# A change to a kernel

A Trainium2 kernel in raw Bass. Each change is traced through the code before it is run; then its result is given, and at the end why.

## The inputs

From the reference program:

~~~python
kernel_name = 'mk_sandwich_d1_jaxref_r4_3d54b5'
_drawn_inputs = setup_inputs
def setup_inputs(seed: int=0):
    np.random.seed(seed)
    _w = jnp.asarray
    def _L0_attn_setup():
        import jax, jax.numpy as jnp
        import numpy as np
        D_M = 256
        D_K = 256
        D_V = 256
        key = jax.random.key(seed)
        k1, k2, k3 = jax.random.split(key, 3)
        t = jax.random.normal(k1, (4, 512, D_M), dtype=jnp.float32)
        W_qkv = jax.random.normal(k2, (2 * D_K + D_V, D_M), dtype=jnp.float32) * (1.0 / np.sqrt(D_M))
        b_qkv = jax.random.normal(k3, (2 * D_K + D_V,), dtype=jnp.float32) * 0.01
        return {'t': t, 'W_qkv': W_qkv, 'b_qkv': b_qkv}
    _L0_attn_in = _L0_attn_setup()
    def _L0_ffn_setup():
        import jax, jax.numpy as jnp
        import numpy as np
        DIM = 256
        HIDDEN = 768
        SCALE = 1.0 / 127.0
        def _dequant(w_int, dtype):
            return w_int.astype(dtype) * jnp.asarray(SCALE, dtype)
        key = jax.random.key(seed)
        k_x, k_g, k_u, k_d = jax.random.split(key, 4)
        x = jax.random.normal(k_x, (4, 512, DIM), dtype=jnp.float32)
        w_gate = jax.random.randint(k_g, (HIDDEN, DIM), -127, 128, dtype=jnp.int32)
        w_up = jax.random.randint(k_u, (HIDDEN, DIM), -127, 128, dtype=jnp.int32)
        w_down = jax.random.randint(k_d, (DIM, HIDDEN), -127, 128, dtype=jnp.int32)
        return {'x': x, 'w_gate': w_gate, 'w_up': w_up, 'w_down': w_down}
    _L0_ffn_in = _L0_ffn_setup()
    _d = {'L0_attn_t': _L0_attn_in['t'], 'L0_attn_W_qkv': _L0_attn_in['W_qkv'], 'L0_attn_b_qkv': _L0_attn_in['b_qkv'], 'L0_ffn_w_gate': _L0_ffn_in['w_gate'], 'L0_ffn_w_up': _L0_ffn_in['w_up'], 'L0_ffn_w_down': _L0_ffn_in['w_down']}
    _x0 = _d['L0_attn_t']
    _d['L0_attn_t'] = jax.random.normal(jax.random.fold_in(jax.random.key(seed), 1), (16, 1024, 256), dtype=_x0.dtype)
    del _x0
    return _d
def setup_inputs(seed=0):
    import zlib
    import numpy as np
    out = dict(_drawn_inputs(seed))
    spreads = {}
    factors = {}
    for name, (base, spread) in spreads.items():
        noise = np.random.default_rng([zlib.crc32(name.encode()), seed]).standard_normal(out[name].shape)
        drawn = base * np.exp(spread * noise) if base else spread * noise
        out[name] = jnp.asarray(drawn.astype(out[name].dtype))
    for name, factor in factors.items():
        out[name] = (out[name] * factor).astype(out[name].dtype)
    return out
~~~

## The kernel

This version passes the check below. Parts that the changes do not touch are left out, as marked.

~~~python
import concourse.bass as bass
from concourse import mybir
from contextlib import ExitStack
import math
B, N, D, F = 16, 1024, 256, 768
NT = N // 128
NC = F // 128
EPS = 1e-5
SCALE = 1.0 / 127.0
XS = 2.0 ** 11
LNP = 15.0 * math.log(2.0)
OS = 2.0 ** -25
ZS = 2.0 ** -20
PL_ON_VECTOR = (1, 4)
HL_ON_VECTOR = (2, 5)
XN_ON_POOL = ((1, 1), (2, 1))
class Lane:
    def __init__(self, engine, known=None):
        self.engine = engine
        self.known = dict(known or {})
        self.told = {}
    def wait_ge(self, sem, value):
        if value > self.known.get(sem.name, 0):
            self.engine.wait_ge(sem, value)
            self.known[sem.name] = value
    def tick(self, sem):
        self.told[sem.name] = self.told.get(sem.name, 0) + 1
        return self.told[sem.name]
def sandwich(nc, x_d, wqkv_d, b_d, wg_d, wu_d, wd_d, out_d):
    f32 = mybir.dt.float32
    f16 = mybir.dt.float16
    i32 = mybir.dt.int32
    ALU = mybir.AluOpType
    ACT = mybir.ActivationFunctionType
    AX = mybir.AxisListType
    ctx = ExitStack()
    with ctx:
        def sb(name, shape, dt=f32):
            return ctx.enter_context(nc.sbuf_tensor(name, shape, dt))
        def two(name, shape, dt=f16, n=2):
            return [sb(f"{name}{i}", shape, dt) for i in range(n)]
        X = two("X", [128, 4, D], f32, 4)
        xs = sb("xs", [128, NT, D])
        xh, xl = two("xh", [128, NT, D]), two("xl", [128, NT, D])
        xTh, xTl = two("xTh", [128, NT, 2, 128]), two("xTl", [128, NT, 2, 128])
        zTh, zTl = sb("zTh", [128, 2, N], f16), sb("zTl", [128, 2, N], f16)
        zw = sb("zw", [128, 2, 512])
        P = sb("P", [128, 2, N])
        Ph, Pl = sb("Ph", [128, 3, N], f16), sb("Pl", [128, 3, N], f16)
        PTh, PTl = two("PTh", [128, NT, 512]), two("PTl", [128, NT, 512])
# ... lines 51 to 57 left out
        Ah, Al = sb("Ah", [128, 2, D], f16), sb("Al", [128, 2, D], f16)
# ... lines 59 to 63 left out
        bq = sb("bq", [128, 2])
# ... lines 65 to 67 left out
        ident = sb("ident", [128, 128])
        flag = sb("flag", [1, 4], i32)
        am = sb("am", [128, 9])
        ax = sb("ax", [1, 6])
        pw = sb("pw", [1, 16])
        sc1 = sb("sc1", [128, 6])
        sc2 = sb("sc2", [128, 6])
# ... lines 75 to 78 left out
        st1, mv1, rs1 = sb("st1", [128, NT, 6]), sb("mv1", [128, NT, 2]), sb("rs1", [128, NT])
        st2, mv2, rs2 = sb("st2", [128, 4, 6]), sb("mv2", [128, 4, 2]), sb("rs2", [128, 4])
        st3, mv3, rs3 = sb("st3", [128, 4, 6]), sb("mv3", [128, 4, 2]), sb("rs3", [128, 4])
        nb1, nb3 = sb("nb1", [128, NT]), sb("nb3", [128, 4])
# ... lines 83 to 85 left out
        ps = ctx.enter_context(nc.psum_tensor("S", [128, 8, 512], f32))
        TB = [ps[:, 4 + k, :] for k in range(2)]
        OB = [ps[:, 6 + k, :] for k in range(2)]
        def sem(name):
            return ctx.enter_context(nc.semaphore(name))
        def sems(name, n):
            return [sem(f"{name}{i}") for i in range(n)]
        bias_in, wqkv_in = sem("bias_in"), sem("wqkv_in")
        ffn_in = sems("ffn_in", 3)
        v_turned, ffn_turned = sem("v_turned"), sems("ffn_turned", 3)
        xs_in, x_turned, X_in = sems("xs_in", 2), sems("x_turned", 2), sems("X_in", 4)
        p_turned, y_turned, stored = sems("p_turned", 3), sem("y_turned"), sems("stored", 4)
        bq_ready, bv_ready, c_ready, A_ready = sem("bq_ready"), sem("bv_ready"), sem("c_ready"), sem("A_ready")
        max_turned, powers_out = sem("max_turned"), sem("powers_out")
        z_done, S_done, Y_done = sem("z_done"), sem("S_done"), sem("Y_done")
        pv_done, dn_done = sems("pv_done", 4), sems("dn_done", 2)
        gate_done, up_done = sem("gate_done"), sem("up_done")
        w_hi = sem("w_hi")
        xn_done, xh_done, zh_done, exp_done, ph_done = (sem(n) for n in ("xn_done", "xh_done", "zh_done", "exp_done", "ph_done"))
# ... lines 105 to 107 left out
        v_step, w_lo = sem("v_step"), sem("w_lo")
        bq_copied, max_ready, pw_ready = sem("bq_copied"), sem("max_ready"), sem("pw_ready")
        sA_ready, attn_scaled, bias_ready, eps2_ready = sem("sA_ready"), sem("attn_scaled"), sem("bias_ready"), sem("eps2_ready")
        ffn_scaled, sc2_ready, flag_ready = sem("ffn_scaled"), sem("sc2_ready"), sem("flag_ready")
        st_done, xst_done, yst_done, x1st_done, dst_done = (sem(n) for n in ("st_done", "xst_done", "yst_done", "x1st_done", "dst_done"))
        xl0_done, zw_done, zl0_done = sem("xl0_done"), sem("zw_done"), sem("zl0_done")
        max_done, nmx_done, pl_vector, rinv_done = sem("max_done"), sem("nmx_done"), sem("pl_vector"), sem("rinv_done")
        ol_done = sems("ol_done", 2)
        y_done, x1_done, hmul_done, hl_vector = sem("y_done"), sem("x1_done"), sem("hmul_done"), sem("hl_vector")
        ft_done, dst_pair = sems("ft_done", 2), sems("dst_pair", 2)
        const_done, g_step = sem("const_done"), sem("g_step")
        nb1_done, xn_pool, xl_done, zl_done, pl_done = (sem(n) for n in ("nb1_done", "xn_pool", "xl_done", "zl_done", "pl_done"))
        rs2_done, c2_done, nb3_done, yl_done, hl_done = (sem(n) for n in ("rs2_done", "c2_done", "nb3_done", "yl_done", "hl_done"))
        rs4_done, c4_done = sems("rs4_done", 2), sems("c4_done", 2)
        def flat(t):
            return t[:, :, :].rearrange("p a b -> p (a b)")
        def half_words(t, n):
            return flat(t).bitcast(f16)[:, 0:n]
        def cols(bank, n=128):
            return bank.rearrange("p (a b) -> p a b", b=n)
        wq_s = flat(hTh[0]).bitcast(f32).rearrange("p (c d) -> p c d", d=D)
        raw = [flat(t).bitcast(i32) for t in (hTl[0], hTh[1], hTl[1])]
        b1 = flat(ft)[0:1, 0:3 * D]
        pa = ps[:, 0:2, 0:D]
        pb_, pc_ = OB[0], OB[1]
        sA, sC, sS, sV, eps2, iV_ = (sc1[:, n:n + 1] for n in range(6))
        fv = half_words(yn, 1024)
        stage = ((half_words(X[0], 1536), half_words(X[1], 1536)), (half_words(X[2], 1536), half_words(X[3], 1536)),
                 (half_words(hf, 3072)[:, 0:1536], half_words(hf, 3072)[:, 1536:3072]))
        def on_vector(i, chosen):
            return sum(c < i for c in chosen)
# ... lines 139 to 152 left out
        def xn_wait(e, b, g):
            if (b, g) in XN_ON_POOL:
                e.wait_ge(xn_pool, 4 * XN_ON_POOL.index((b, g)) + 4)
            else:
                e.wait_ge(xn_done, 4 * (2 * b + g + 1 - sum(k < (b, g) for k in XN_ON_POOL)))
        def xl_wait(e, b, g):
            if b == 0:
                e.wait_ge(xl0_done, g + 1)
            elif b > 0:
                e.wait_ge(xl_done, 2 * b + g - 1)
        def zl_wait(e, b, g, dj):
            if b == 0:
                e.wait_ge(zl0_done, 2 * g + dj + 1)
            elif b > 0:
                e.wait_ge(zl_done, 4 * (b - 1) + 2 * g + dj + 1)
        def pv_wait(e, b, g):
            e.wait_ge(pv_done[1], 2 * b + g + 1)
            e.wait_ge(pv_done[3], 2 * b + g + 1)
        def load_x(s, b, g):
            xl_wait(s, b - 1, g)
            s.engine.dma_start(xs[:, 4 * g:4 * g + 4, :],
                               x_d[b, :, :].rearrange("(p t) d -> p t d", t=NT)[:, 4 * g:4 * g + 4, :]).then_inc(xs_in[g], 16)
        def turn_x(s, b, g, low):
            k, gs = b % 2, slice(4 * g, 4 * g + 4)
            src, dst = ((xh, xTh), (xl, xTl))[low]
            if low:
                xl_wait(s, b, g)
            else:
                s.wait_ge(xh_done, 2 * b + g + 1)
            s.wait_ge(S_done, 16 * (b - 1))
            s.engine.dma_start_transpose(dst[k][:, gs, :, :].rearrange("p t d n -> p (t d) n"),
                                         src[k][:, gs, :].rearrange("p t d -> p (t d)")).then_inc(x_turned[g], 16)
        def reload(s, b, g):
            k = (2 * b + g) % 4
            s.wait_ge(stored[k], 32 * (b // 2))
            if b < 2:
                s.wait_ge(ffn_turned[b], 32)
            s.engine.dma_start(X[k][:, :, :], x_d[b, :, :].rearrange("(p t) d -> p t d", t=NT)[:, 4 * g:4 * g + 4, :]
                               ).then_inc(X_in[k], 16)
# ... lines 192 to 212 left out
        def load_ffn(s, n):
            dram = (wg_d, wu_d, wd_d)[n]
            s.engine.dma_start(raw[n].rearrange("p (c d) -> p c d", d=dram.shape[1]),
                               dram.rearrange("(c p) d -> p c d", p=128)).then_inc(ffn_in[n], 16)
        def turn_v(s, low):
            s.wait_ge(w_lo if low else w_hi, 2)
            s.engine.dma_start_transpose((Vl if low else Vh)[:, :, :, :].rearrange("p a b n -> p (a b) n"),
                                         fv[:, 512 * low:512 * low + 512]).then_inc(v_turned, 16)
# ... lines 221 to 225 left out
        def constants(p):
            p.engine.memset(ident[:, :], 0.0).then_inc(g_step, 1)
            p.wait_ge(g_step, p.tick(g_step))
            p.engine.affine_select(out=ident[:, :], in_=ident[:, :], compare_op=ALU.not_equal, fill=1.0, base=0,
                                   pattern=[[-1, 128]], channel_multiplier=1).then_inc(const_done, 1)
            p.engine.memset(one1[:, :], 1.0).then_inc(const_done, 1)
            p.engine.memset(mhalf[:, :], -0.5).then_inc(const_done, 1)
        def inv_std(p, rs, var, eps, mul=None):
            p.engine.tensor_scalar(rs, var, scalar1=eps, scalar2=mul, op0=ALU.add,
                                   **({} if mul is None else {"op1": ALU.mult})).then_inc(g_step, 1)
            p.wait_ge(g_step, p.tick(g_step))
            p.wait_ge(const_done, 3)
            return p.engine.tensor_tensor(out=rs, in0=rs, in1=mhalf[:, 0:rs.shape[1]], op=ALU.pow)
        def neg_mean(p, nb, mean, rs):
            p.engine.tensor_tensor(out=nb, in0=mean, in1=rs, op=ALU.mult).then_inc(g_step, 1)
            p.wait_ge(g_step, p.tick(g_step))
            return p.engine.tensor_scalar(nb, nb, scalar1=-1.0, scalar2=None, op0=ALU.mult)
        def x_norm(p, b, g):
            gs = slice(4 * g, 4 * g + 4)
            p.wait_ge(xst_done, 4 * (2 * b + g + 1))
            if b:
                xn_wait(p, b - 1, g)
            inv_std(p, rs1[:, gs], mv1[:, gs, 1], EPS, XS ** -2).then_inc(g_step, 1)
            p.wait_ge(g_step, p.tick(g_step))
            neg_mean(p, nb1[:, gs], mv1[:, gs, 0], rs1[:, gs]).then_inc(nb1_done, 1)
        def x_hat_pool(p, b, g):
            p.wait_ge(nb1_done, 2 * b + g + 1)
            for t in range(4 * g, 4 * g + 4):
                p.engine.tensor_scalar(xs[:, t, :], xs[:, t, :], scalar1=rs1[:, t:t + 1], scalar2=nb1[:, t:t + 1],
                                       op0=ALU.mult, op1=ALU.add).then_inc(xn_pool, 1)
        def x_low(p, b, g):
            k, gs = b % 2, slice(4 * g, 4 * g + 4)
            p.wait_ge(xh_done, 2 * b + g + 1)
            xn_wait(p, b, g)
            pv_wait(p, b - 2, 1)
            p.engine.tensor_tensor(out=xl[k][:, gs, :], in0=xs[:, gs, :], in1=xh[k][:, gs, :], op=ALU.subtract
                                   ).then_inc(xl_done if b else xl0_done, 1)
        def z_low(p, b, g):
            p.wait_ge(S_done, 16 * (b - 1) + 8 * (g + 1))
            for dj in range(2):
                p.wait_ge(zw_done, 4 * b + 2 * g + dj + 1)
                p.wait_ge(zh_done, 4 * b + 2 * g + dj + 1)
                p.engine.tensor_tensor(out=zTl[:, dj, g * 512:(g + 1) * 512], in0=zw[:, dj, :],
                                       in1=zTh[:, dj, g * 512:(g + 1) * 512], op=ALU.subtract
                                       ).then_inc(zl_done if b else zl0_done, 1)
        def p_low(p, b, i):
            m = 8 * b + i
            p.wait_ge(exp_done, m + 1)
            p.wait_ge(ph_done, m + 1)
            p.wait_ge(p_turned[m % 3], 32 * (m // 3))
            p.engine.tensor_tensor(out=Pl[:, m % 3, :], in0=P[:, m % 2, :], in1=Ph[:, m % 3, :], op=ALU.subtract
                                   ).then_inc(pl_vector if i in PL_ON_VECTOR else pl_done, 1)
# ... lines 278 to 321 left out
                                   ).then_inc(c4_done[pair], 1)
        def load_weights(a):
            a.engine.dma_start(b1, b_d.rearrange("(a n) -> a n", a=1)).then_inc(bias_in, 16)
            a.engine.dma_start(wq_s, wqkv_d.rearrange("(c p) d -> p c d", p=128)).then_inc(wqkv_in, 16)
        def A_high(a):
            a.wait_ge(sA_ready, 1)
            a.engine.activation(Ah[:, :, :], pa, ACT.Copy, scale=sA).then_inc(w_hi, 1)
        def V_high(a):
            a.wait_ge(wqkv_in, 16)
            a.wait_ge(attn_scaled, 5)
            a.engine.activation(fv[:, 0:512], wq_s[:, 4:6, :], ACT.Copy, scale=sV).then_inc(w_hi, 1)
        def ffn_high(a, n):
            a.wait_ge(ffn_scaled, 6)
            a.wait_ge(ffn_in[n], 16)
            a.engine.activation(stage[n][0], raw[n], ACT.Copy, scale=sc2[:, n:n + 1]).then_inc(w_hi, 1)
        def x_hat(a, b, g):
            a.wait_ge(nb1_done, 2 * b + g + 1)
            for t in range(4 * g, 4 * g + 4):
                a.engine.activation(xs[:, t, :], xs[:, t, :], ACT.Identity, bias=nb1[:, t:t + 1], scale=rs1[:, t:t + 1]
                                    ).then_inc(xn_done, 1)
        def x_high(a, b, g):
            gs = slice(4 * g, 4 * g + 4)
            xn_wait(a, b, g)
            pv_wait(a, b - 2, 1)
            a.engine.activation(xh[b % 2][:, gs, :], xs[:, gs, :], ACT.Copy).then_inc(xh_done, 1)
        def z_high(a, b, g, bank):
            a.wait_ge(bias_ready, 1)
            a.wait_ge(S_done, 16 * (b - 1) + 8 * (g + 1))
            for dj in range(2):
                a.wait_ge(z_done, 4 * b + 2 * g + dj + 1)
                a.engine.activation(zTh[:, dj, g * 512:(g + 1) * 512], ps[:, bank + dj, :], ACT.Identity,
                                    bias=cb[:, dj:dj + 1], scale=ZS).then_inc(zh_done, 1)
# ... lines 354 to 404 left out
        def scaled(v, dst, src, k):
            return v.engine.tensor_scalar(dst, src, scalar1=k, scalar2=None, op0=ALU.mult)
        def abs_max(v, n, src):
            return v.engine.tensor_reduce(am[:, n:n + 1], src, axis=AX.XY if len(src.shape) == 3 else AX.X, op=ALU.max,
                                          apply_absolute_value=True)
        def copy_bq(v):
            v.wait_ge(bq_ready, 1)
            v.engine.tensor_copy(bq[:, :], pb_[:, 0:2]).then_inc(bq_copied, 1)
        def V_max(v):
            v.wait_ge(wqkv_in, 16)
            abs_max(v, 1, wq_s[:, 4:6, :]).then_inc(max_ready, 1)
        def c_max(v):
            v.wait_ge(c_ready, 1)
            v.wait_ge(bv_ready, 1)
            abs_max(v, 5, pc_[:, 0:2]).then_inc(v_step, 1)
            v.wait_ge(v_step, v.tick(v_step))
            scaled(v, am[:, 5:6], am[:, 5:6], 2.0 ** -10).then_inc(v_step, 1)
            v.tick(v_step)
        def A_max(v):
            v.wait_ge(A_ready, 1)
            abs_max(v, 0, pa).then_inc(v_step, 1)
            v.wait_ge(v_step, v.tick(v_step))
            v.engine.tensor_tensor(out=am[:, 0:1], in0=am[:, 0:1], in1=am[:, 5:6], op=ALU.max).then_inc(max_ready, 1)
        def powers(v, c0, c1, bank, floor, turn):
            n = c1 - c0
            up, down_ = pw[0:1, 2 * c0:2 * c0 + n], pw[0:1, 2 * c0 + n:2 * c0 + 2 * n]
            v.wait_ge(max_turned, turn)
            v.engine.tensor_reduce(ax[0:1, c0:c1], bank[0:1, 0:n * 128].rearrange("p (a n) -> p a n", n=128),
                                   axis=AX.X, op=ALU.max).then_inc(v_step, 1)
            v.wait_ge(v_step, v.tick(v_step))
            v.engine.tensor_scalar(ax[0:1, c0:c1], ax[0:1, c0:c1], scalar1=floor, scalar2=None, op0=ALU.max).then_inc(v_step, 1)
            v.wait_ge(v_step, v.tick(v_step))
            v.engine.tensor_scalar(up.bitcast(i32), ax[0:1, c0:c1].bitcast(i32), scalar1=0x7F800000, scalar2=None,
                                   op0=ALU.bitwise_and).then_inc(v_step, 1)
            v.wait_ge(v_step, v.tick(v_step))
            v.engine.reciprocal(down_, up).then_inc(pw_ready, 1)
        def scale_A(v):
            v.wait_ge(powers_out, 1)
            scaled(v, sA, pb_[:, 386:387], 2.0 ** 14).then_inc(sA_ready, 1)
        def A_low(v):
            v.wait_ge(sA_ready, 1)
            v.wait_ge(w_hi, 1)
            v.engine.scalar_tensor_tensor(out=Al[:, :, :], in0=pa, scalar=sA, in1=Ah[:, :, :], op0=ALU.mult, op1=ALU.subtract
                                          ).then_inc(w_lo, 1)
        def attention_scales(v):
            pA, pV, iA, iV = (pb_[:, 384 + i:385 + i] for i in range(4))
            for dst, src, k in ((sC, iA, 2.0 ** 5), (sS, pA, 2.0 ** -20), (sV, iV, 2.0 ** 14), (iV_, iV, 1.0),
                                (eps2, iV, EPS ** 0.5)):
                scaled(v, dst, src, k).then_inc(attn_scaled, 1)
            v.wait_ge(attn_scaled, 5)
            scaled(v, cb[:, :], pc_[:, 0:2], sC).then_inc(v_step, 1)
            v.tick(v_step)
            v.engine.tensor_tensor(out=eps2, in0=eps2, in1=eps2, op=ALU.mult).then_inc(eps2_ready, 1)
            scaled(v, bvb[:, :], pc_[:, 256:512], iV_).then_inc(bias_ready, 1)
        def V_low(v):
            v.wait_ge(w_hi, 2)
            v.engine.scalar_tensor_tensor(out=fv[:, 512:1024], in0=wq_s[:, 4:6, :], scalar=sV, in1=fv[:, 0:512],
                                          op0=ALU.mult, op1=ALU.subtract).then_inc(w_lo, 1)
        def ffn_max(v, n):
            v.wait_ge(ffn_in[n], 16)
            abs_max(v, 2 + n, raw[n]).then_inc(max_ready, 1)
        def ffn_scales(v):
            v.wait_ge(powers_out, 2)
            pG, pU, pD, iG, iU, iD = (OB[1][:, 384 + i:385 + i] for i in range(6))
            for dst, src, k in ((sc2[:, 0:1], iG, 2.0 ** 6), (sc2[:, 1:2], iU, 2.0 ** 6), (sc2[:, 2:3], iD, 2.0 ** 6),
                                (sc2[:, 3:4], pG, SCALE * 2.0 ** -17), (sc2[:, 4:5], iG, 2.0 ** -13),
                                (sc2[:, 5:6], iG, 2.0 ** 10 * EPS ** 0.5 / (SCALE * SCALE))):
                scaled(v, dst, src, k).then_inc(ffn_scaled, 1)
            v.wait_ge(ffn_scaled, 6)
            v.engine.tensor_reduce(ax[0:1, 5:6], ax[0:1, 2:5], axis=AX.X, op=ALU.max).then_inc(v_step, 1)
            v.wait_ge(v_step, v.tick(v_step))
            v.engine.tensor_scalar(flag[0:1, 0:1], ax[0:1, 5:6], scalar1=2.0 ** 11, scalar2=None, op0=ALU.is_gt
                                   ).then_inc(flag_ready, 1)
            for n in (1, 2):
                v.engine.scalar_tensor_tensor(out=sc2[:, 5:6], in0=sc2[:, 5:6], scalar=2.0 ** -6, in1=sc2[:, n:n + 1],
                                              op0=ALU.mult, op1=ALU.mult).then_inc(v_step, 1)
                v.wait_ge(v_step, v.tick(v_step))
            v.engine.tensor_tensor(out=sc2[:, 5:6], in0=sc2[:, 5:6], in1=sc2[:, 5:6], op=ALU.mult).then_inc(sc2_ready, 1)
        def ffn_low(v, n):
            v.wait_ge(w_hi, 3 + n)
            v.engine.scalar_tensor_tensor(out=stage[n][1], in0=raw[n], scalar=sc2[:, n:n + 1], in1=stage[n][0],
                                          op0=ALU.mult, op1=ALU.subtract).then_inc(w_lo, 1)
        def x_stats(v, b, g):
            ts = range(4 * g, 4 * g + 4)
            v.wait_ge(xs_in[g], 16 * (b + 1))
            v.wait_ge(nb1_done, 2 * (b - 1) + g + 1)
            for t in ts:
                v.engine.bn_stats(st1[:, t, :], xs[:, t, :]).then_inc(st_done, 1)
            first = [v.tick(st_done) for t in ts]
            for t, n in zip(ts, first):
                v.wait_ge(st_done, n)
                v.engine.bn_aggr(mv1[:, t, :], st1[:, t, :]).then_inc(xst_done, 1)
        def z_float(v, b, g, bank):
            for dj in range(2):
                v.wait_ge(zh_done, 4 * b + 2 * g + dj + 1)
                v.wait_ge(z_done, 4 * b + 2 * g + dj + 1)
                zl_wait(v, b if g else b - 1, 1 - g, dj)
                v.engine.tensor_scalar(zw[:, dj, :], ps[:, bank + dj, :], scalar1=ZS, scalar2=cb[:, dj:dj + 1],
                                       op0=ALU.mult, op1=ALU.add).then_inc(zw_done, 1)
        def row_max(v, b, i, bank):
            c, m = i % 4, 8 * b + i
            v.wait_ge(S_done, 2 * m + 2)
            v.wait_ge(nmx_done, m - 3)
            v.engine.tensor_reduce(mxs[:, c:c + 1], ps[:, bank:bank + 2, :].rearrange("p a n -> p (a n)"), axis=AX.X, op=ALU.max,
                                   negate=True).then_inc(max_done, 1)
            v.wait_ge(max_done, m + 1)
            v.wait_ge(exp_done, m - 3)
            v.engine.tensor_scalar(nmx[:, c:c + 1], mxs[:, c:c + 1], scalar1=sS, scalar2=LNP, op0=ALU.mult, op1=ALU.add
                                   ).then_inc(nmx_done, 1)
        def row_inverse(v, b, g):
            v.wait_ge(exp_done, 8 * b + 4 * g + 4)
            v.wait_ge(y_done, 8 * (b - 2) + 4 * g + 4)
            v.engine.reciprocal(rinv[:, b % 2, 4 * g:4 * g + 4], rsum[:, b % 2, 4 * g:4 * g + 4]).then_inc(rinv_done, 1)
# ... lines 518 to 524 left out
        def y_tile(t):
            return TB[t // 2][:, (t % 2) * 256:(t % 2) * 256 + 256]
# ... lines 527 to 568 left out
        def d_tile(t):
            return TB[t // 2][:, (t % 2) * 256:(t % 2) * 256 + 256]
# ... lines 571 to 589 left out
        def passes(t, out, terms, start=True, stop=True):
            for i, (s, m) in enumerate(terms):
                done = t.engine.matmul(out, s, m, start=(start and i == 0), stop=(stop and i == len(terms) - 1))
            return done
        def pairs(*operands):
            return [term for sh, sl, mh, ml in operands for term in ((sh, mh), (sh, ml), (sl, mh))]
        def biases(t):
            t.wait_ge(bias_in, 16)
            t.wait_ge(const_done, 3)
            for c in range(2):
                done = t.engine.matmul(pb_[:, c:c + 1], b1[0:1, c * 128:(c + 1) * 128], one1[0:1, 0:1], start=True, stop=True)
            done.then_inc(bq_ready, 1)
            t.engine.matmul(pc_[:, 256:512], one1[0:1, :], b1[0:1, 2 * D:3 * D], start=True, stop=True).then_inc(bv_ready, 1)
        def keep_busy(t, n, sem, value):
            t.wait_ge(sem, value)
            words = ident[:, :].bitcast(f16)
            for _ in range(n):
                t.engine.matmul(ps[:, 5, 0:256], words[:, 0:128], words[:, :], start=True, stop=True)
        def c_product(t):
            t.wait_ge(wqkv_in, 16)
            t.wait_ge(bq_copied, 1)
            for dj in range(2):
                for c in range(2):
                    done = t.engine.matmul(pc_[:, dj:dj + 1], wq_s[:, 2 + c, dj * 128:(dj + 1) * 128], bq[:, c:c + 1],
                                           start=(c == 0), stop=(c == 1))
            done.then_inc(c_ready, 1)
        def A_product(t):
            for di in range(2):
                for c in range(2):
                    done = t.engine.matmul(pa[:, di, :], wq_s[:, c, di * 128:(di + 1) * 128], wq_s[:, 2 + c, :],
                                           start=(c == 0), stop=(c == 1))
            done.then_inc(A_ready, 1)
        def turn_max(t, c0, c1, bank, ready, free=None):
            t.wait_ge(max_ready, ready)
            if free:
                t.wait_ge(*free)
            for c in range(c0, c1):
                done = t.engine.matmul(bank[0:1, (c - c0) * 128:(c - c0 + 1) * 128], am[:, c:c + 1], ident[:, :],
                                       start=True, stop=True)
            done.then_inc(max_turned, 1)
        def spread_powers(t, c0, c1, bank, turn):
            n = c1 - c0
            t.wait_ge(pw_ready, turn)
            t.engine.matmul(bank[:, 384:384 + 2 * n], one1[0:1, :], pw[0:1, 2 * c0:2 * c0 + 2 * n], start=True, stop=True
                            ).then_inc(powers_out, 1)
        def project_z(t, b, g, bank, free0, free1):
            k = b % 2
            t.wait_ge(w_hi, 1)
            t.wait_ge(w_lo, 1)
            t.wait_ge(x_turned[g], 32 * (b + 1))
            for dj, free in enumerate((free0, free1)):
                if free:
                    t.wait_ge(*free)
                js = slice(dj * 128, (dj + 1) * 128)
                passes(t, cols(ps[:, bank + dj, :]), pairs(*(
                    (Ah[:, di, js], Al[:, di, js], xTh[k][:, 4 * g:4 * g + 4, di, :], xTl[k][:, 4 * g:4 * g + 4, di, :])
                    for di in range(2)))).then_inc(z_done, 1)
        def score(t, b, i, bank, free0, free1):
            g, k, qs = i // 4, b % 2, slice(i * 128, i * 128 + 128)
            t.wait_ge(zh_done, 4 * b + 2 * g + 2)
            zl_wait(t, b, g, 1)
            t.wait_ge(x_turned[0], 32 * (b + 1))
            t.wait_ge(x_turned[1], 32 * (b + 1))
            for half, free in enumerate((free0, free1)):
                if free:
                    t.wait_ge(*free)
                ks = slice(4 * half, 4 * half + 4)
                passes(t, cols(ps[:, bank + half, :]), pairs(*(
                    (zTh[:, dj, qs], zTl[:, dj, qs], xTh[k][:, ks, dj, :], xTl[k][:, ks, dj, :]) for dj in range(2)))
                ).then_inc(S_done, 1)
        def attend(t, b, g, u, free=None):
            dh, q0, k = u // 2, 4 * (u % 2), b % 2
            ds = slice(dh * 128, (dh + 1) * 128)
            for i in range(4):
                m = 8 * b + 4 * g + i
                t.wait_ge(p_turned[m % 3], 32 * (m // 3 + 1))
            xl_wait(t, b, 0)
            xl_wait(t, b, 1)
            if free:
                t.wait_ge(*free)
            passes(t, OB[dh], pairs(*((xh[k][:, kt, ds], xl[k][:, kt, ds], PTh[g][:, kt, :], PTl[g][:, kt, :])
                                      for kt in range(q0, q0 + 4))), q0 == 0, q0 == 4).then_inc(pv_done[u], 1)
# ... lines 672 to 884 left out
        def _(engine):
            p = Lane(engine)
            constants(p)
            x_norm(p, 0, 0)
            x_norm(p, 0, 1)
            x_norm(p, 1, 0)
            x_norm(p, 1, 1)
            p_low(p, 0, 0)
            x_hat_pool(p, 1, 1)
# ... lines 894 to 1037 left out
        def _(engine):
            a = Lane(engine)
            load_weights(a)
            x_hat(a, 0, 0)
            x_high(a, 0, 0)
            x_hat(a, 0, 1)
            x_high(a, 0, 1)
            A_high(a)
            V_high(a)
            z_high(a, 0, 0, 0)
# ... lines 1048 to 1345 left out
        def _(engine):
            v = Lane(engine)
            copy_bq(v)
            x_stats(v, 0, 0)
            x_stats(v, 0, 1)
            V_max(v)
            c_max(v)
            A_max(v)
            x_low(v, 0, 0)
            powers(v, 0, 2, pb_, 2.0 ** -100, 1)
            scale_A(v)
            x_low(v, 0, 1)
            A_low(v)
            attention_scales(v)
            V_low(v)
            z_float(v, 0, 0, 0)
            z_low(v, 0, 0)
# ... lines 1363 to 1376 left out
            row_max(v, 0, 5, 6)
            row_max(v, 0, 6, 0)
            p_low(v, 0, 4)
            powers(v, 2, 5, OB[1], 1.0, 2)
            ffn_scales(v)
            z_float(v, 1, 0, 2)
            row_max(v, 0, 7, 4)
# ... lines 1384 to 1802 left out
        def _(engine):
            t = Lane(engine)
            biases(t)
            keep_busy(t, 24, const_done, 3)
            c_product(t)
            A_product(t)
            keep_busy(t, 2, const_done, 3)
            turn_max(t, 0, 2, pb_, 2)
            keep_busy(t, 3, const_done, 3)
            spread_powers(t, 0, 2, pb_, 1)
            keep_busy(t, 8, const_done, 3)
            project_z(t, 0, 0, 0, (w_lo, 1), (w_lo, 1))
            project_z(t, 0, 1, 2, (w_lo, 1), (w_lo, 1))
            score(t, 0, 0, 4, None, None)
            score(t, 0, 1, 6, (attn_scaled, 5), (bias_ready, 1))
            score(t, 0, 2, 0, None, None)
            score(t, 0, 3, 2, (zw_done, 3), (zw_done, 4))
            score(t, 0, 4, 4, (exp_done, 1), (exp_done, 1))
            score(t, 0, 5, 6, (exp_done, 2), (exp_done, 2))
            score(t, 0, 6, 0, (exp_done, 3), (exp_done, 3))
            project_z(t, 1, 0, 2, (exp_done, 4), (exp_done, 4))
            turn_max(t, 2, 5, OB[1], 5, (exp_done, 6))
            spread_powers(t, 2, 5, OB[1], 2)
            score(t, 0, 7, 4, (exp_done, 5), (exp_done, 5))
            attend(t, 0, 0, 0, (exp_done, 6))
            attend(t, 0, 0, 2, (ffn_scaled, 6))
            score(t, 1, 0, 0, (exp_done, 7), (exp_done, 7))
            attend(t, 0, 0, 3)
            attend(t, 0, 0, 1)
            project_z(t, 1, 1, 0, (exp_done, 9), (exp_done, 9))
            score(t, 1, 1, 2, None, None)
            project_v(t, 0, 0, (exp_done, 8), (exp_done, 8))
            attend(t, 0, 1, 0, (ol_done[0], 1))
            score(t, 1, 2, 0, (zw_done, 7), (zw_done, 8))
            attend(t, 0, 1, 2, (ol_done[1], 1))
            score(t, 1, 3, 2, (exp_done, 10), (exp_done, 10))
            attend(t, 0, 1, 3)
            attend(t, 0, 1, 1)
            score(t, 1, 4, 0, (exp_done, 11), (exp_done, 11))
            project_v(t, 0, 1, (x1_done, 2), (x1_done, 4))
            score(t, 1, 5, 2, (exp_done, 12), (exp_done, 12))
            score(t, 1, 6, 0, (exp_done, 13), (exp_done, 13))
            score(t, 1, 7, 2, (exp_done, 14), (exp_done, 14))
            t.wait_ge(flag_ready, 1)
            for n in range(3):
                t.wait_ge(ffn_turned[n], 32)
            wide = engine.value_load(flag[0:1, 0:1], min_val=0, max_val=128)
            with engine.If(wide == 0):
                second_part(Lane(engine, t.known), False)
            with engine.Else():
                second_part(Lane(engine, t.known), True)
_INS = ["L0_attn_t", "L0_attn_W_qkv", "L0_attn_b_qkv", "L0_ffn_w_gate", "L0_ffn_w_up", "L0_ffn_w_down"]
def kernel(**inputs):
# ... lines 1856 to 1861 left out
    for name in _INS:
        a = _np.ascontiguousarray(inputs[name])
        arrays[f"in_{name}"] = a
        args.append(nc.dram_tensor(f"in_{name}", a.shape, _mybir.dt.from_np(a.dtype), kind="ExternalInput").ap())
    out = nc.dram_tensor("out_x", (B, N, D), _mybir.dt.float32, kind="ExternalOutput").ap()
# ... lines 1867 to 1870 left out
~~~

## The check

Each version is built for the chip and then run in the instruction-level simulator with its race detector on. The run must end, and the outputs must be finite and agree with the reference within bounds. A version can fail by a data race, a semaphore race, a deadlock, NaN or inf, wrong values, a read of memory that it has not written, or a refusal by the build. The simulator fills memory that was never written with NaN and refuses most reads of bytes that still belong to an earlier tile.

## Change 1, to the kernel above

~~~diff
--- before.py
+++ after.py
@@ -13,7 +13,8 @@
 ZS = 2.0 ** -20
 PL_ON_VECTOR = (1, 4)
 HL_ON_VECTOR = (2, 5)
-XN_ON_POOL = ((1, 1), (2, 1))
+XN_ON_VECTOR = ((0, 0),)
+XN_ON_POOL = ((0, 1), (1, 1), (2, 1))
 class Lane:
     def __init__(self, engine, known=None):
         self.engine = engine
@@ -68,6 +69,8 @@
         ident = sb("ident", [128, 128])
         flag = sb("flag", [1, 4], i32)
         am = sb("am", [128, 9])
+        rq, rk, bqa = sb("rq", [128, 2]), sb("rk", [128, 2]), sb("bqa", [128, 2])
+        size, pow2 = sb("size", [128, 2]), sb("pow2", [128, 2])
         ax = sb("ax", [1, 6])
         pw = sb("pw", [1, 16])
         sc1 = sb("sc1", [128, 6])
@@ -90,13 +93,15 @@
             return ctx.enter_context(nc.semaphore(name))
         def sems(name, n):
             return [sem(f"{name}{i}") for i in range(n)]
-        bias_in, wqkv_in = sem("bias_in"), sem("wqkv_in")
+        bias_in, wqk_in, wv_in = sem("bias_in"), sem("wqk_in"), sem("wv_in")
         ffn_in = sems("ffn_in", 3)
         v_turned, ffn_turned = sem("v_turned"), sems("ffn_turned", 3)
         xs_in, x_turned, X_in = sems("xs_in", 2), sems("x_turned", 2), sems("X_in", 4)
+        x0_turned = sems("x0_turned", 2)
         p_turned, y_turned, stored = sems("p_turned", 3), sem("y_turned"), sems("stored", 4)
         bq_ready, bv_ready, c_ready, A_ready = sem("bq_ready"), sem("bv_ready"), sem("c_ready"), sem("A_ready")
         max_turned, powers_out = sem("max_turned"), sem("powers_out")
+        bound_out = sems("bound_out", 2)
         z_done, S_done, Y_done = sem("z_done"), sem("S_done"), sem("Y_done")
         pv_done, dn_done = sems("pv_done", 4), sems("dn_done", 2)
         gate_done, up_done = sem("gate_done"), sem("up_done")
@@ -111,6 +116,7 @@
         ffn_scaled, sc2_ready, flag_ready = sem("ffn_scaled"), sem("sc2_ready"), sem("flag_ready")
         st_done, xst_done, yst_done, x1st_done, dst_done = (sem(n) for n in ("st_done", "xst_done", "yst_done", "x1st_done", "dst_done"))
         xl0_done, zw_done, zl0_done = sem("xl0_done"), sem("zw_done"), sem("zl0_done")
+        xn_vector, row_size = sem("xn_vector"), sems("row_size", 2)
         max_done, nmx_done, pl_vector, rinv_done = sem("max_done"), sem("nmx_done"), sem("pl_vector"), sem("rinv_done")
         ol_done = sems("ol_done", 2)
         y_done, x1_done, hmul_done, hl_vector = sem("y_done"), sem("x1_done"), sem("hmul_done"), sem("hl_vector")
@@ -132,6 +138,7 @@
         pb_, pc_ = OB[0], OB[1]
         sA, sC, sS, sV, eps2, iV_ = (sc1[:, n:n + 1] for n in range(6))
         fv = half_words(yn, 1024)
+        ones = flat(PTh[0]).bitcast(f32)[:, 0:128]
         stage = ((half_words(X[0], 1536), half_words(X[1], 1536)), (half_words(X[2], 1536), half_words(X[3], 1536)),
                  (half_words(hf, 3072)[:, 0:1536], half_words(hf, 3072)[:, 1536:3072]))
         def on_vector(i, chosen):
@@ -153,8 +160,10 @@
         def xn_wait(e, b, g):
             if (b, g) in XN_ON_POOL:
                 e.wait_ge(xn_pool, 4 * XN_ON_POOL.index((b, g)) + 4)
+            elif (b, g) in XN_ON_VECTOR:
+                e.wait_ge(xn_vector, 4)
             else:
-                e.wait_ge(xn_done, 4 * (2 * b + g + 1 - sum(k < (b, g) for k in XN_ON_POOL)))
+                e.wait_ge(xn_done, 4 * (2 * b + g + 1 - sum(k < (b, g) for k in XN_ON_POOL + XN_ON_VECTOR)))
         def xl_wait(e, b, g):
             if b == 0:
                 e.wait_ge(xl0_done, g + 1)
@@ -175,13 +184,14 @@
         def turn_x(s, b, g, low):
             k, gs = b % 2, slice(4 * g, 4 * g + 4)
             src, dst = ((xh, xTh), (xl, xTl))[low]
+            done = x_turned[g] if b or low else x0_turned[g]
             if low:
                 xl_wait(s, b, g)
             else:
                 s.wait_ge(xh_done, 2 * b + g + 1)
             s.wait_ge(S_done, 16 * (b - 1))
             s.engine.dma_start_transpose(dst[k][:, gs, :, :].rearrange("p t d n -> p (t d) n"),
-                                         src[k][:, gs, :].rearrange("p t d -> p (t d)")).then_inc(x_turned[g], 16)
+                                         src[k][:, gs, :].rearrange("p t d -> p (t d)")).then_inc(done, 16)
         def reload(s, b, g):
             k = (2 * b + g) % 4
             s.wait_ge(stored[k], 32 * (b // 2))
@@ -230,6 +240,7 @@
                                    pattern=[[-1, 128]], channel_multiplier=1).then_inc(const_done, 1)
             p.engine.memset(one1[:, :], 1.0).then_inc(const_done, 1)
             p.engine.memset(mhalf[:, :], -0.5).then_inc(const_done, 1)
+            p.engine.memset(ones, 1.0).then_inc(const_done, 1)
         def inv_std(p, rs, var, eps, mul=None):
             p.engine.tensor_scalar(rs, var, scalar1=eps, scalar2=mul, op0=ALU.add,
                                    **({} if mul is None else {"op1": ALU.mult})).then_inc(g_step, 1)
@@ -245,20 +256,24 @@
             p.wait_ge(xst_done, 4 * (2 * b + g + 1))
             if b:
                 xn_wait(p, b - 1, g)
+                p.wait_ge(xh_done, 2 * b + g - 1)
             inv_std(p, rs1[:, gs], mv1[:, gs, 1], EPS, XS ** -2).then_inc(g_step, 1)
             p.wait_ge(g_step, p.tick(g_step))
             neg_mean(p, nb1[:, gs], mv1[:, gs, 0], rs1[:, gs]).then_inc(nb1_done, 1)
+        def x_hat_at(b, t):
+            return xs[:, t, :] if b else P[:, t // 4, (t % 4) * D:(t % 4) * D + D]
         def x_hat_pool(p, b, g):
             p.wait_ge(nb1_done, 2 * b + g + 1)
             for t in range(4 * g, 4 * g + 4):
-                p.engine.tensor_scalar(xs[:, t, :], xs[:, t, :], scalar1=rs1[:, t:t + 1], scalar2=nb1[:, t:t + 1],
+                p.engine.tensor_scalar(x_hat_at(b, t), xs[:, t, :], scalar1=rs1[:, t:t + 1], scalar2=nb1[:, t:t + 1],
                                        op0=ALU.mult, op1=ALU.add).then_inc(xn_pool, 1)
         def x_low(p, b, g):
             k, gs = b % 2, slice(4 * g, 4 * g + 4)
             p.wait_ge(xh_done, 2 * b + g + 1)
             xn_wait(p, b, g)
             pv_wait(p, b - 2, 1)
-            p.engine.tensor_tensor(out=xl[k][:, gs, :], in0=xs[:, gs, :], in1=xh[k][:, gs, :], op=ALU.subtract
+            src = xs[:, gs, :] if b else P[:, g, :].rearrange("p (t d) -> p t d", d=D)
+            p.engine.tensor_tensor(out=xl[k][:, gs, :], in0=src, in1=xh[k][:, gs, :], op=ALU.subtract
                                    ).then_inc(xl_done if b else xl0_done, 1)
         def z_low(p, b, g):
             p.wait_ge(S_done, 16 * (b - 1) + 8 * (g + 1))
@@ -322,18 +337,26 @@
                                    ).then_inc(c4_done[pair], 1)
         def load_weights(a):
             a.engine.dma_start(b1, b_d.rearrange("(a n) -> a n", a=1)).then_inc(bias_in, 16)
-            a.engine.dma_start(wq_s, wqkv_d.rearrange("(c p) d -> p c d", p=128)).then_inc(wqkv_in, 16)
+            rows = wqkv_d.rearrange("(c p) d -> p c d", p=128)
+            a.engine.dma_start(wq_s[:, 0:4, :], rows[:, 0:4, :]).then_inc(wqk_in, 16)
+            a.engine.dma_start(wq_s[:, 4:6, :], rows[:, 4:6, :]).then_inc(wv_in, 16)
         def A_high(a):
+            a.wait_ge(A_ready, 1)
             a.wait_ge(sA_ready, 1)
             a.engine.activation(Ah[:, :, :], pa, ACT.Copy, scale=sA).then_inc(w_hi, 1)
         def V_high(a):
-            a.wait_ge(wqkv_in, 16)
+            a.wait_ge(wv_in, 16)
             a.wait_ge(attn_scaled, 5)
             a.engine.activation(fv[:, 0:512], wq_s[:, 4:6, :], ACT.Copy, scale=sV).then_inc(w_hi, 1)
         def ffn_high(a, n):
             a.wait_ge(ffn_scaled, 6)
             a.wait_ge(ffn_in[n], 16)
             a.engine.activation(stage[n][0], raw[n], ACT.Copy, scale=sc2[:, n:n + 1]).then_inc(w_hi, 1)
+        def x_first_high(a, g):
+            a.wait_ge(nb1_done, g + 1)
+            for t in range(4 * g, 4 * g + 4):
+                done = a.engine.activation(xh[0][:, t, :], xs[:, t, :], ACT.Identity, bias=nb1[:, t:t + 1], scale=rs1[:, t:t + 1])
+            done.then_inc(xh_done, 1)
         def x_hat(a, b, g):
             a.wait_ge(nb1_done, 2 * b + g + 1)
             for t in range(4 * g, 4 * g + 4):
@@ -410,21 +433,39 @@
         def copy_bq(v):
             v.wait_ge(bq_ready, 1)
             v.engine.tensor_copy(bq[:, :], pb_[:, 0:2]).then_inc(bq_copied, 1)
-        def V_max(v):
-            v.wait_ge(wqkv_in, 16)
-            abs_max(v, 1, wq_s[:, 4:6, :]).then_inc(max_ready, 1)
-        def c_max(v):
-            v.wait_ge(c_ready, 1)
-            v.wait_ge(bv_ready, 1)
-            abs_max(v, 5, pc_[:, 0:2]).then_inc(v_step, 1)
+            v.wait_ge(bq_copied, 1)
+            v.engine.tensor_reduce(bqa[:, :], bq[:, :].rearrange("p (c n) -> p c n", n=1), axis=AX.X, op=ALU.max,
+                                   apply_absolute_value=True).then_inc(v_step, 1)
+            v.tick(v_step)
+        def row_sizes(v):
+            v.wait_ge(wqk_in, 16)
+            for dst, c in ((rq, 0), (rk, 2)):
+                v.engine.tensor_reduce(dst[:, :], wq_s[:, c:c + 2, :], axis=AX.X, op=ALU.max, apply_absolute_value=True
+                                       ).then_inc(v_step, 1)
+                v.tick(v_step)
+            v.wait_ge(v_step, v.told[v_step.name])
+            v.engine.scalar_tensor_tensor(out=rq[:, :], in0=bqa[:, :], scalar=2.0 ** -10, in1=rq[:, :], op0=ALU.mult, op1=ALU.add
+                                          ).then_inc(v_step, 1)
             v.wait_ge(v_step, v.tick(v_step))
-            scaled(v, am[:, 5:6], am[:, 5:6], 2.0 ** -10).then_inc(v_step, 1)
-            v.tick(v_step)
-        def A_max(v):
-            v.wait_ge(A_ready, 1)
-            abs_max(v, 0, pa).then_inc(v_step, 1)
+            v.engine.tensor_tensor(out=rq[:, :], in0=rq[:, :], in1=rk[:, :], op=ALU.mult).then_inc(row_size[0], 1)
+        def V_row_sizes(v):
+            v.wait_ge(wv_in, 16)
+            abs_max(v, 1, wq_s[:, 4:6, :]).then_inc(row_size[1], 1)
+        def bound(v, n):
+            v.wait_ge(bound_out[n], 1)
+            v.engine.tensor_scalar(size[:, n:n + 1], pb_[:, 8 + n:9 + n], scalar1=2.0 ** -100, scalar2=None, op0=ALU.max
+                                   ).then_inc(v_step, 1)
             v.wait_ge(v_step, v.tick(v_step))
-            v.engine.tensor_tensor(out=am[:, 0:1], in0=am[:, 0:1], in1=am[:, 5:6], op=ALU.max).then_inc(max_ready, 1)
+            v.engine.tensor_scalar(pow2[:, n:n + 1].bitcast(i32), size[:, n:n + 1].bitcast(i32), scalar1=0x7F800000, scalar2=None,
+                                   op0=ALU.bitwise_and).then_inc(v_step, 1)
+            v.wait_ge(v_step, v.tick(v_step))
+            v.engine.reciprocal(size[:, n:n + 1], pow2[:, n:n + 1]).then_inc(v_step, 1)
+            v.wait_ge(v_step, v.tick(v_step))
+        def x_hat_vector(v, b, g):
+            v.wait_ge(nb1_done, 2 * b + g + 1)
+            for t in range(4 * g, 4 * g + 4):
+                v.engine.tensor_scalar(x_hat_at(b, t), xs[:, t, :], scalar1=rs1[:, t:t + 1], scalar2=nb1[:, t:t + 1],
+                                       op0=ALU.mult, op1=ALU.add).then_inc(xn_vector, 1)
         def powers(v, c0, c1, bank, floor, turn):
             n = c1 - c0
             up, down_ = pw[0:1, 2 * c0:2 * c0 + n], pw[0:1, 2 * c0 + n:2 * c0 + 2 * n]
@@ -439,15 +480,17 @@
             v.wait_ge(v_step, v.tick(v_step))
             v.engine.reciprocal(down_, up).then_inc(pw_ready, 1)
         def scale_A(v):
-            v.wait_ge(powers_out, 1)
-            scaled(v, sA, pb_[:, 386:387], 2.0 ** 14).then_inc(sA_ready, 1)
+            scaled(v, sA, size[:, 0:1], 2.0 ** 14).then_inc(sA_ready, 1)
         def A_low(v):
+            v.wait_ge(A_ready, 1)
             v.wait_ge(sA_ready, 1)
             v.wait_ge(w_hi, 1)
             v.engine.scalar_tensor_tensor(out=Al[:, :, :], in0=pa, scalar=sA, in1=Ah[:, :, :], op0=ALU.mult, op1=ALU.subtract
                                           ).then_inc(w_lo, 1)
         def attention_scales(v):
-            pA, pV, iA, iV = (pb_[:, 384 + i:385 + i] for i in range(4))
+            pA, iA, iV = pow2[:, 0:1], size[:, 0:1], size[:, 1:2]
+            v.wait_ge(c_ready, 1)
+            v.wait_ge(bv_ready, 1)
             for dst, src, k in ((sC, iA, 2.0 ** 5), (sS, pA, 2.0 ** -20), (sV, iV, 2.0 ** 14), (iV_, iV, 1.0),
                                 (eps2, iV, EPS ** 0.5)):
                 scaled(v, dst, src, k).then_inc(attn_scaled, 1)
@@ -464,7 +507,7 @@
             v.wait_ge(ffn_in[n], 16)
             abs_max(v, 2 + n, raw[n]).then_inc(max_ready, 1)
         def ffn_scales(v):
-            v.wait_ge(powers_out, 2)
+            v.wait_ge(powers_out, 1)
             pG, pU, pD, iG, iU, iD = (OB[1][:, 384 + i:385 + i] for i in range(6))
             for dst, src, k in ((sc2[:, 0:1], iG, 2.0 ** 6), (sc2[:, 1:2], iU, 2.0 ** 6), (sc2[:, 2:3], iD, 2.0 ** 6),
                                 (sc2[:, 3:4], pG, SCALE * 2.0 ** -17), (sc2[:, 4:5], iG, 2.0 ** -13),
@@ -496,7 +539,8 @@
                 v.engine.bn_aggr(mv1[:, t, :], st1[:, t, :]).then_inc(xst_done, 1)
         def z_float(v, b, g, bank):
             for dj in range(2):
-                v.wait_ge(zh_done, 4 * b + 2 * g + dj + 1)
+                if b or g:
+                    v.wait_ge(zh_done, 4 * b + 2 * g + dj + 1)
                 v.wait_ge(z_done, 4 * b + 2 * g + dj + 1)
                 zl_wait(v, b if g else b - 1, 1 - g, dj)
                 v.engine.tensor_scalar(zw[:, dj, :], ps[:, bank + dj, :], scalar1=ZS, scalar2=cb[:, dj:dj + 1],
@@ -606,7 +650,7 @@
             for _ in range(n):
                 t.engine.matmul(ps[:, 5, 0:256], words[:, 0:128], words[:, :], start=True, stop=True)
         def c_product(t):
-            t.wait_ge(wqkv_in, 16)
+            t.wait_ge(wqk_in, 16)
             t.wait_ge(bq_copied, 1)
             for dj in range(2):
                 for c in range(2):
@@ -619,6 +663,15 @@
                     done = t.engine.matmul(pa[:, di, :], wq_s[:, c, di * 128:(di + 1) * 128], wq_s[:, 2 + c, :],
                                            start=(c == 0), stop=(c == 1))
             done.then_inc(A_ready, 1)
+        def sum_rows(t, n):
+            t.wait_ge(const_done, 4)
+            t.wait_ge(row_size[n], 1)
+            out = pb_[:, 8 + n:9 + n]
+            if n:
+                t.engine.matmul(out, ones, am[:, 1:2], start=True, stop=True).then_inc(bound_out[1], 1)
+            else:
+                t.engine.matmul(out, ones, rq[:, 0:1], start=True, stop=False)
+                t.engine.matmul(out, ones, rq[:, 1:2], start=False, stop=True).then_inc(bound_out[0], 1)
         def turn_max(t, c0, c1, bank, ready, free=None):
             t.wait_ge(max_ready, ready)
             if free:
@@ -632,11 +685,29 @@
             t.wait_ge(pw_ready, turn)
             t.engine.matmul(bank[:, 384:384 + 2 * n], one1[0:1, :], pw[0:1, 2 * c0:2 * c0 + 2 * n], start=True, stop=True
                             ).then_inc(powers_out, 1)
+        def first_z(t, g, bank, late):
+            high, low_x, low_A = ((Ah, xTh, 0), (Ah, xTl, 1), (Al, xTh, 2))
+            kinds = (high, low_x, low_A) if late == 2 else (high, low_A, low_x)
+            for a, x, kind in kinds:
+                if kind == 0:
+                    t.wait_ge(w_hi, 1)
+                    t.wait_ge(x0_turned[g], 16)
+                elif kind == 1:
+                    t.wait_ge(x_turned[g], 16)
+                else:
+                    t.wait_ge(w_lo, 1)
+                for dj in range(2):
+                    for di in range(2):
+                        done = t.engine.matmul(cols(ps[:, bank + dj, :]), a[:, di, dj * 128:(dj + 1) * 128],
+                                               x[0][:, 4 * g:4 * g + 4, di, :], start=(kind == 0 and di == 0),
+                                               stop=(kind == late and di == 1))
+                    if kind == late:
+                        done.then_inc(z_done, 1)
         def project_z(t, b, g, bank, free0, free1):
             k = b % 2
             t.wait_ge(w_hi, 1)
             t.wait_ge(w_lo, 1)
-            t.wait_ge(x_turned[g], 32 * (b + 1))
+            t.wait_ge(x_turned[g], 32 * b + 16)
             for dj, free in enumerate((free0, free1)):
                 if free:
                     t.wait_ge(*free)
@@ -648,8 +719,11 @@
             g, k, qs = i // 4, b % 2, slice(i * 128, i * 128 + 128)
             t.wait_ge(zh_done, 4 * b + 2 * g + 2)
             zl_wait(t, b, g, 1)
-            t.wait_ge(x_turned[0], 32 * (b + 1))
-            t.wait_ge(x_turned[1], 32 * (b + 1))
+            if b == 0:
+                t.wait_ge(x0_turned[0], 16)
+                t.wait_ge(x0_turned[1], 16)
+            t.wait_ge(x_turned[0], 32 * b + 16)
+            t.wait_ge(x_turned[1], 32 * b + 16)
             for half, free in enumerate((free0, free1)):
                 if free:
                     t.wait_ge(*free)
@@ -887,6 +961,7 @@
             constants(p)
             x_norm(p, 0, 0)
             x_norm(p, 0, 1)
+            x_hat_pool(p, 0, 1)
             x_norm(p, 1, 0)
             x_norm(p, 1, 1)
             p_low(p, 0, 0)
@@ -1038,10 +1113,8 @@
         def _(engine):
             a = Lane(engine)
             load_weights(a)
-            x_hat(a, 0, 0)
-            x_high(a, 0, 0)
-            x_hat(a, 0, 1)
-            x_high(a, 0, 1)
+            x_first_high(a, 0)
+            x_first_high(a, 1)
             A_high(a)
             V_high(a)
             z_high(a, 0, 0, 0)
@@ -1348,14 +1421,15 @@
             copy_bq(v)
             x_stats(v, 0, 0)
             x_stats(v, 0, 1)
-            V_max(v)
-            c_max(v)
-            A_max(v)
+            row_sizes(v)
+            x_hat_vector(v, 0, 0)
             x_low(v, 0, 0)
-            powers(v, 0, 2, pb_, 2.0 ** -100, 1)
+            bound(v, 0)
             scale_A(v)
             x_low(v, 0, 1)
             A_low(v)
+            V_row_sizes(v)
+            bound(v, 1)
             attention_scales(v)
             V_low(v)
             z_float(v, 0, 0, 0)
@@ -1377,7 +1451,7 @@
             row_max(v, 0, 5, 6)
             row_max(v, 0, 6, 0)
             p_low(v, 0, 4)
-            powers(v, 2, 5, OB[1], 1.0, 2)
+            powers(v, 2, 5, OB[1], 1.0, 1)
             ffn_scales(v)
             z_float(v, 1, 0, 2)
             row_max(v, 0, 7, 4)
@@ -1805,14 +1879,12 @@
             biases(t)
             keep_busy(t, 24, const_done, 3)
             c_product(t)
+            sum_rows(t, 0)
             A_product(t)
-            keep_busy(t, 2, const_done, 3)
-            turn_max(t, 0, 2, pb_, 2)
-            keep_busy(t, 3, const_done, 3)
-            spread_powers(t, 0, 2, pb_, 1)
-            keep_busy(t, 8, const_done, 3)
-            project_z(t, 0, 0, 0, (w_lo, 1), (w_lo, 1))
-            project_z(t, 0, 1, 2, (w_lo, 1), (w_lo, 1))
+            keep_busy(t, 14, const_done, 3)
+            first_z(t, 0, 0, 2)
+            first_z(t, 1, 2, 1)
+            sum_rows(t, 1)
             score(t, 0, 0, 4, None, None)
             score(t, 0, 1, 6, (attn_scaled, 5), (bias_ready, 1))
             score(t, 0, 2, 0, None, None)
@@ -1821,8 +1893,8 @@
             score(t, 0, 5, 6, (exp_done, 2), (exp_done, 2))
             score(t, 0, 6, 0, (exp_done, 3), (exp_done, 3))
             project_z(t, 1, 0, 2, (exp_done, 4), (exp_done, 4))
-            turn_max(t, 2, 5, OB[1], 5, (exp_done, 6))
-            spread_powers(t, 2, 5, OB[1], 2)
+            turn_max(t, 2, 5, OB[1], 3, (exp_done, 6))
+            spread_powers(t, 2, 5, OB[1], 1)
             score(t, 0, 7, 4, (exp_done, 5), (exp_done, 5))
             attend(t, 0, 0, 0, (exp_done, 6))
             attend(t, 0, 0, 2, (ffn_scaled, 6))
~~~

### Trace

1. The hunks in order, without judgement.
   - Constants: `XN_ON_VECTOR=((0,0),)`, and `XN_ON_POOL` gains `(0,1)`.
   - Buffers: `rq`, `rk`, `bqa`, `size`, `pow2`, each [128,2] f32. `ones` is a view of 128 f32 columns over `PTh[0]`.
   - Semaphores: `wqkv_in` splits into `wqk_in` and `wv_in`. `x0_turned`, `bound_out`, `xn_vector` and `row_size` are new.
   - `xn_wait` and `turn_x`: new branches and counts.
   - `constants`: a fourth memset. `x_norm`: an extra `xh_done` wait.
   - `x_hat_at` and `x_low`: batch 0 x-hat lives in `P`.
   - `load_weights`: two DMAs for the weights. `A_high`: waits `A_ready`. `x_first_high` is new.
   - Vector: `row_sizes`, `V_row_sizes`, `bound` and `x_hat_vector` replace `V_max`, `c_max`, `A_max` and the first `powers`.
   - `attention_scales` reads SBUF scales. `z_float` drops its `zh_done` wait for b=g=0.
   - Tensor: `sum_rows` (bank 6, columns 8 and 9) and `first_z` (banks 0 to 3); `x_turned` counts change.
   - Engine bodies: new call orders, `turn_max` at 3, `powers` and `spread_powers` at turn 1.

2. Are the `xn` counts right? For (0,0) the wait is `xn_vector` 4, and for (0,1) it is `xn_pool` 4. For (1,0) it is `4*(3-2)`=4, which is `x_hat(1,0)`'s four ticks. For (1,1) the index is 1, giving 8, after Pool's first four. These match.

3. Can `x_turned` counts be met? In batch 0 only the low turn ticks `x_turned[g]`, reaching 16. Batch 1 adds 32, so `32*b+16`=48. `score` and `first_z` also wait on `x0_turned`. The split keeps the high and low batch 0 DMAs on separate semaphores, so 16 really is full completion.

4. Does `P` as x-hat storage survive? Tile t=5 goes to `P[:,1,256:512]`, inside [128,2,1024]. `x_low` reads `P[:,g,:]` after `xn_wait`. Softmax writes to `P` depend on scores, which wait `zh_done` and the `x_turned` counts that follow `xl0_done`. The body of exp is left out, but its input needs those scores, so the reads are over.

5. Is `xs` reused early? `load_x(1,g)` waits `xl0_done` g+1. Before that tick, `x_low(0,g)` waited `xh_done` (the Scalar reader of `xs`) and `xn_wait` (the Vector or Pool reader). `x_norm(1,g)` rewrites `rs1` and `nb1` after `xn_wait(0,g)` and `xh_done` g+1. Both readers are covered.

6. Who writes `ones`, and until when? The Pool memset is the fourth `const_done` tick, and `sum_rows` waits 4. 128 f32 equals 256 half words of a 4096-word row. `sum_rows(t,1)` precedes every score on Tensor, where matmuls complete in order, and a turn of P must follow a score. No overlap.

7. Bank 6: `copy_bq` reads columns 0 and 1, and `c_product` waits `bq_copied` before `sum_rows(0)` writes column 8. `bound(0)` reads it after `bound_out[0]`. `sum_rows(1)` waits `row_size[1]`, incremented by `V_row_sizes` after `bound(0)` has waited out its steps. `score(0,1,6)` waits `attn_scaled` 5, after `bound(1)`. Operands are legal: one PSUM input each, 4-byte types, SBUF for the matmul operands.

8. Is there a cycle? Vector `bound(1)` needs `sum_rows(1)`, which sits behind `first_z`, which needs `w_lo` 1. `A_low` gives that before `V_row_sizes`. `A_high` needs `A_ready` and `sA_ready`, and neither depends on z. `V_high` needs `attn_scaled`, after `bound(1)`. No cycle in the printed part. `turn_max` at 3 equals the three `ffn_max` ticks now that the two earlier increments are gone.

9. `first_z(t, 0, 0, 2)`: which banks, and who still holds them? `pa = ps[:, 0:2, 0:D]`, so A itself lies in banks 0 and 1, columns 0 to 255. `A_product` fills it and `A_ready` announces it. It has two readers: Scalar `A_high`, ticking `w_hi` to 1, and Vector `A_low`, ticking `w_lo` to 1.
   The old code called `project_z(t, 0, 0, 0, (w_lo, 1), (w_lo, 1))` and waited `w_lo` at its head as well, covering both readers.
   With late=2 the kinds run high, low_x, low_A. The first trip waits only `w_hi` 1 and `x0_turned[0]` 16, then issues a matmul with start=True to `cols(ps[:, 0, :])`, all 512 columns. dj=1 does the same to bank 1. The `w_lo` wait comes in the third kind, after eight matmuls have been issued into the two banks.

10. Could `x0_turned[0]` order `A_low` anyway? That DMA waits `xh_done` 1 and `S_done` -16, which is no wait. `xh_done` comes from `x_first_high(a,0)`, issued before `A_high`. The DMA queue bodies are left out, but nothing in `turn_x` mentions `w_lo`. Could the intervening wait `x_turned[0]` 16 help? It follows the first four matmuls, and it descends from `x_low(0,0)`, which Vector issues before `A_low`.
   `w_hi` 1 does not help either, since `A_low` itself waits for exactly that value: `v.wait_ge(w_hi, 1)`. At `w_hi`=1 both Tensor's write and Vector's read of banks 0 and 1 are released. `A_low` reads `in0=pa`, so it may read z partial sums in place of A. Vector and Tensor are also in one bank and quadrant together, which the Trainium skill's PSUM page names as a collision. This is a write against a read with no order.

11. `z_float(v,0,0,0)`: the dropped `zh_done` wait leaves Scalar's `z_high(a,0,0,0)` and Vector both reading bank 0+dj after `z_done`. `bias_ready` only gates Scalar after `attention_scales`, and Vector goes on through `V_low` to `z_float`. `V_low` waits `w_hi` 2, which is `V_high`, the instruction just before `z_high`. The two reads are unordered, and the same PSUM page counts Scalar read against Vector read in one bank as a collision. This is a second conflict, later than step 10.

12. `first_z(t,1,2,1)` uses banks 2 and 3, which have no earlier owner. Its kinds are high, low_A, low_x, so z_done ticks come on the last kind, giving 4 in all. That is consistent.

13. Weighing: the counts, space reuse and the `P` detour hold. The early high pass into banks 0 and 1 against `A_low`'s read of `pa` is unordered on every printed path, and comes first. The unordered pair of reads at `z_float` follows. Wrong values could result from the first, but the race detector is expected to meet the unordered access before any comparison. The forecast is a data race in PSUM banks 0 and 1.

Verdict before the run: it fails with a data race (chance of passing: 4 in 100).

### Result

The version failed with a data race.

~~~text
PsumBankConflict: PSUM bank conflict (core 0): PE WRITE(S) and the earlier DVE READ(S) both use PSUM bank 0, partitions 0-31, and nothing orders them: the earlier instruction is DVE instruction #33 and engine PE is only synchronized with DVE instructions through #31.
Prior Instruction I-7024 : DVE TensorScalarPtr wait:S[w_hi]>=1 out=[dt.float16@Al_set:[[512, 128], [1, 512]]] in=[dt.float32@S_set:[[4096, 128], [512, 2], [1, 256]], dt.float32@sc1_set:[[6, 128], [1, 1]], dt.float16@Ah_set:[[512, 128], [1, 512]]] op0=AluOpType.mult reverse0=False op1=AluOpType.subtract reverse1=False apply_transpose=False is_tensor_scalar_addr=False is_scalar_tensor_tensor=True is_tensor_tensor_scan=False negate_second_output=False  update:S[w_lo]++1
Current Instruction I-11785 :  PE Matmult wait:S[x0_turned0]>=16 out=[dt.float32@S_set:[[4096, 128], [1, 512]]] in=[dt.float16@xTh0_set:[[2048, 128], [256, 4], [1, 128]], dt.float16@Ah_set:[[512, 128], [1, 128]]] start_tensor_calc=True stop_tensor_calc=False tile_size=(128, 128) tile_position=(0, 0) 
~~~

## Trying a fix

Steps 9 and 10 found it: PE's Matmult waiting `x0_turned0` 16 is `first_z(t, 0, 0, 2)`; DVE #33, waiting `w_hi` 1, is `A_low`. The patch supplies `w_lo` 1 before bank 0 and also restores step 11's dropped `zh_done` wait.

~~~diff
--- before.py
+++ after.py
@@ -540,6 +540,5 @@
         def z_float(v, b, g, bank):
             for dj in range(2):
-                if b or g:
-                    v.wait_ge(zh_done, 4 * b + 2 * g + dj + 1)
+                v.wait_ge(zh_done, 4 * b + 2 * g + dj + 1)
                 v.wait_ge(z_done, 4 * b + 2 * g + dj + 1)
                 zl_wait(v, b if g else b - 1, 1 - g, dj)
@@ -693,4 +692,6 @@
                     t.wait_ge(w_hi, 1)
                     t.wait_ge(x0_turned[g], 16)
+                    if bank == 0:
+                        t.wait_ge(w_lo, 1)
                 elif kind == 1:
                     t.wait_ge(x_turned[g], 16)
~~~

`w_lo` 1 is raised by `A_low`, after `A_high`, so both readers of `pa` finish before the first matmul into banks 0 and 1. `A_low` needs nothing from `first_z`, so no cycle arises. The restored wait puts `z_high` before `z_float`; `z_high` needs `bias_ready`, which Vector raises earlier. Banks 2 and 3 keep their early pass. The remaining risk is a hidden fault in the new scale bounds or in left-out queue orders. Chance of passing: 83 in 100.

The patched version passed the check.

The pass bears out the bank 0 cause; the patched version was not run on a chip. The patch cures that fault. The `zh_done` hunk was not tested alone, so the runs do not show that it was needed; `z_high` waiting `zw_done` for b=g=0 only, with that hunk left out, was another place.

The new wait moves eight matmuls, the high and low_x kinds of `first_z(t, 0, 0, 2)`, behind `A_low`. `first_z(t, 1, 2, 1)` already stood behind the `w_lo` wait of that call's third kind, and its high and low_A kinds still precede its `x_turned[1]` wait.

## Why change 1 failed

The deciding rule is in the Trainium skill's PSUM page: two engines on one bank and quadrant need an order. Here Tensor's write must also follow the last read of A, which it overwrites. Before the change, `project_z` waited `w_lo` 1 ahead of its first matmul, so both readers of `pa` were done. A chip could be harmed too: a collision error with wrong data, or A overwritten before it is read.

The trace in hindsight. The forecast was right. Steps 9 and 10 decided it, and they hold. The message reports exactly that pair. The second fault, in step 11, is in no message: it stands by the code and its effect alone was not run. The patched version does not have it, because the `zh_done` wait is unconditional again. Step 4 leaned on the left-out body of exp. Step 10 left the DMA queue bodies unseen, and step 8 judged cycles from printed parts only.

To carry over. When a wait is moved later inside a producer to start matmuls early, list every reader of the PSUM banks it overwrites and check that each one's completion is ordered, directly or through other waits, before the producer's first write to that bank, whatever its start flag. A semaphore value that such a reader itself waits for does not show that the reader has finished.
